# A change to a kernel

A Trainium2 kernel in raw Bass. Each change is traced through the code before it is run; then its result is given, and at the end why.

## The inputs

From the reference program:

~~~python
kernel_name = 'mk_adj_preln_d2_adj_r2_09d77f'
~~~

The reference program's inputs, by name, type and shape:

~~~text
x: float32 [32, 256, 128]
adj: float32 [256, 256]
L0_gnn_W: float32 [128, 128]
L0_gnn_a: float32 [256, 1]
L1_gnn_Wg0: float32 [128, 128]
L1_gnn_bg0: float32 [128]
L1_gnn_Wg1: float32 [128, 128]
L1_gnn_bg1: float32 [128]
L1_gnn_Wih: float32 [4, 512, 128]
L1_gnn_Whh: float32 [4, 512, 128]
L1_gnn_bih: float32 [4, 512]
L1_gnn_bhh: float32 [4, 512]
~~~

## The kernel

This version passes the check below. Parts that the changes do not touch are left out, as marked.

~~~python
import concourse.bass as bass
from concourse import mybir
from contextlib import ExitStack
def preln_gat_gcn_lstm_kernel(
    nc: bass.Bass,
    x: bass.AP,
    adj: bass.AP,
    adj_t: bass.AP,
    w_gat: bass.AP,
    w_gat_t: bass.AP,
    a_gat: bass.AP,
    w_gcn0: bass.AP,
    b_gcn0: bass.AP,
    w_gcn1: bass.AP,
    b_gcn1: bass.AP,
    w_ih_t: bass.AP,
    w_hh_t: bass.AP,
    b_ih_t: bass.AP,
    b_hh_t: bass.AP,
    out: bass.AP,
):
    fp32 = mybir.dt.float32
    fp32r = mybir.dt.float32r
    ALU = mybir.AluOpType
    ACT = mybir.ActivationFunctionType
    B, N, D = x.shape
    P = 128
    assert D == P and N == 2 * P
    TILES = B * N // P
    PAIRS = B // 2
    NODES = B * N
    QUARTER = TILES // 4
    X_GROUPS = [(0, 4), (4, 4), (8, 8)] + [(c * QUARTER, QUARTER) for c in range(1, 4)]
    FIRST = 3
    PN = 2 * N
    EPS = 1e-5
    SLOPE = 0.2
    SLOPE_RATIO = SLOPE / (1.0 - SLOPE)
    MASKED = -1e30
    SKIPS = 4
    GCN_LOADS = 8
    GATES = 4
    I, F, G, O = range(GATES)
    x_v = x.rearrange("b (u p) f -> p (b u) f", p=P)
    out_v = out.rearrange("b (u p) f -> p (b u) f", p=P)
    ctx = ExitStack()
    with ctx:
        def sb(name, shape, dt=fp32):
            return ctx.enter_context(nc.sbuf_tensor(name, shape, dt))
        def sem(name):
            return ctx.enter_context(nc.semaphore(name))
        xs = sb("xs", [P, TILES, D])
        with ExitStack() as first_skips:
            wl_of = [[first_skips.enter_context(nc.sbuf_tensor(f"wl_{part}0", [P, 2, 2, GATES * D], fp32r))]
                     for part in ("hi", "lo")]
        result0 = sb("result0", [P, 2, 8 * N])
        for part, name in zip(wl_of, ("hi", "lo")):
            part.append(sb(f"wl_{name}1", [P, 2, 2, GATES * D], fp32r))
        work = sb("work", [P, 8192])
        s_hi = sb("s_hi", [P, 4, 512], fp32r)
        s_lo = sb("s_lo", [P, 4, 512], fp32r)
        v_norm = sb("v_norm", [P, 4, D])
        with ExitStack() as raw:
            adj_raw = raw.enter_context(nc.sbuf_tensor("adj_raw", [P, 2, N], fp32))
            adjT_raw = raw.enter_context(nc.sbuf_tensor("adjT_raw", [P, 2, N], fp32))
# ... lines 66 to 89 left out
        stats = sb("stats", [P, 2, TILES, 6])
# ... lines 91 to 103 left out
        with ExitStack() as early:
            def sb_early(name, shape):
                return early.enter_context(nc.sbuf_tensor(name, shape, fp32))
# ... lines 107 to 113 left out
        with ExitStack() as parts_end:
            h_lo = parts_end.enter_context(nc.sbuf_tensor("h_lo", [P, NODES], fp32r))
# ... lines 116 to 118 left out
        R_C, R_TC, R_IG, R_H = 4, 5, 6, 7
        RUN = [0, 22, 43]
        RUNS = [22, 21, 21]
        def one_row(r):
            return lw[:, 1, r, :]
        ps = ctx.enter_context(nc.psum_tensor("ps", [P, 8, 512], fp32))
# ... lines 125 to 129 left out
        x_in = [sem(f"x_in{c}") for c in range(len(X_GROUPS))]
# ... lines 131 to 149 left out
        stats_ok = sem("stats_ok")
        ln_ok = sem("ln_ok")
# ... lines 152 to 168 left out
        a_x1 = sem("a_x1")
# ... lines 170 to 194 left out
        BESIDE = 4
        TURNED = 4 + F
        def ticks(eng, depth, unroll, body, first=0, beside=None, lag=0):
            def alive(t):
                return lambda s: 0 <= t - s < PAIRS
            lead = depth + 1 + (PAIRS - depth - 1) % unroll
            for t in range(first, lead):
                body(t, t, alive(t))
            with eng.Fori(0, (PAIRS - lead) // unroll) as it:
                for k in range(unroll):
                    body(it * unroll + (lead + k), lead + k, lambda s: True)
            for t in range(PAIRS, PAIRS + depth):
                body(t, t, alive(t))
                u = t - PAIRS - lag
                if beside and 0 <= u < BESIDE:
                    beside(u, u, alive(u))
        def after(eng, s, n, least=0):
            if not isinstance(n, int) or n > least:
                eng.wait_ge(s, n)
        ROUNDS = ([(2, 8 * i, 8 * i + 4) for i in range(B // 8)]
                  + [(3, (16 * i, u), (16 * i, u + 1)) for i in range(B // 16) for u in (0, 2)]
                  + [(4, 16 * i, 16 * i + 8) for i in range(B // 16)])
        LAST = 4
        END = len(ROUNDS) - 1
        WITHIN = PAIRS // 2
        SUMMED = [8, 9, 15]
        HALVED = [12, 13, 15, 14]
        def added(q):
            if q in SUMMED:
                return e_out, SUMMED.index(q) + 1
            return d_out, q + 1 - sum(e < q for e in SUMMED)
        def bank_out(q):
            if q < WITHIN:
                k, par = divmod(q, 2)
                return 4 * par + F if k == 0 else 4 * (1 - par) + I
            return [G, F, O, I][q - WITHIN] if q < WITHIN + 4 else q - WITHIN
        def steps_of(r):
            return ROUNDS[r][0]
        def chunk_of(r, par):
            return ROUNDS[r][1 + par]
        def cols_of(r, par):
            if steps_of(r) == 3:
                return 16 * (RUNS[0] if chunk_of(r, par)[1] == 0 else RUNS[1])
            return 512
        def gates_of(p):
            return GATES * p - 1
        def parts_of(p):
            return p - 1 if p == LAST else p
        gate_base, act_base, h_base, part_base, fc_base = [0], [0], [0], [0], [0]
        for p, _, _ in ROUNDS:
# ... lines 245 to 250 left out
        def acts_before(r, k):
            return act_base[r] + (0 if k == 0 else GATES + 5 * (k - 1))
# ... lines 253 to 265 left out
        def like_window(buf2d, r, par):
            cols = cols_of(r, par)
            w = P if steps_of(r) != 3 else cols // 8
            return buf2d[:, 0:cols].rearrange("f (c m) -> f c m", m=w)
        result_of = [result[:, i, :] for result in (result0, result1) for i in range(2)]
        def wl(part, p, m):
            return wl_of[part][(p - 1) // 2][:, (p - 1) % 2, m, :]
        block = ctx.enter_context(nc.Block())
        @block.sync
        def _(sp):
            for (lo, cnt), arrived in zip(X_GROUPS, x_in):
                sp.dma_start(xs[:, lo:lo + cnt, :], x_v[:, lo:lo + cnt, :]).then_inc(arrived, 16)
            sp.dma_start(wraw[:, 0], w_ih_t).then_inc(lstm_w_in, 16)
            sp.dma_start(wraw[:, 1], w_hh_t).then_inc(lstm_w_in, 16)
            sp.dma_start(wg_raw[:, 0], w_gcn0).then_inc(gcn_w_in, 16)
            sp.dma_start(wg_raw[:, 1], w_gcn1).then_inc(gcn_w_in, 16)
            sp.dma_start(bl_raw[:, 0], b_ih_t.rearrange("f s g -> f (s g)")).then_inc(gcn_w_in, 16)
            sp.dma_start(bl_raw[:, 1], b_hh_t.rearrange("f s g -> f (s g)")).then_inc(gcn_w_in, 16)
            sp.wait_ge(b_zero, 1)
            for r in (0, 32, 64):
                sp.dma_start(b_raw[r:r + 1, :], b_gcn0.rearrange("(o f) -> o f", o=1)).then_inc(gcn_w_in, 16)
            sp.dma_start(b1_col[:, :], b_gcn1.rearrange("(f o) -> f o", o=1)).then_inc(gcn_w_in, 16)
            def store(q, lo, hi):
                sp.wait_ge(*added(q))
                sp.dma_start(out_v[:, q * 4 + lo:q * 4 + hi, :], xs[:, q * 4 + lo:q * 4 + hi, :]).then_inc(stored, 16)
            for q in range(PAIRS - len(HALVED)):
                store(q, 0, 4)
            for q in HALVED:
                store(q, 0, 2)
            sp.wait_ge(stored, 16 * (PAIRS + len(HALVED)))
        @block.gpsimd
        def _(pool):
            n = 0
            def done(ins):
                nonlocal n
                n += 1
                ins.then_inc(pool_step, 1)
                pool.wait_ge(pool_step, n)
# ... lines 304 to 311 left out
            def norm_scale(which, lo, cnt):
# ... lines 313 to 324 left out
                done(nc.gpsimd.tensor_tensor(sc, a, half[:, 0:cnt], ALU.pow))
                nc.gpsimd.tensor_tensor(sh, c, sc, ALU.mult).then_inc(ln_ok, cnt // 4)
                pool.wait_ge(ln_ok, which * PAIRS + (lo + cnt) // 4)
            for c, (lo, cnt) in enumerate(X_GROUPS):
                if c < FIRST:
                    pool.wait_ge(ln_var, 2 * c + 2)
                    sc, sh = scale[:, 0, lo:lo + cnt], shift[:, 0, lo:lo + cnt]
                    done(nc.gpsimd.tensor_tensor(sc, ln_v[:, 0, lo:lo + cnt], half[:, 0:cnt], ALU.pow))
                    nc.gpsimd.tensor_tensor(sh, ln_v[:, 2, lo:lo + cnt], sc, ALU.mult).then_inc(ln_ok, cnt // 4)
                else:
                    pool.wait_ge(stats_ok, lo + cnt)
                    norm_scale(0, lo, cnt)
                if c == FIRST - 1:
# ... lines 338 to 343 left out
            for b in range(2):
                done(nc.gpsimd.tensor_copy(rs_parts[0:64, b], rs_full[0:64]))
                done(nc.gpsimd.tensor_copy(rs_parts[96:P, b], rs_full[96:P]))
                done(nc.gpsimd.tensor_tensor(rs_parts[64:96, b], rs_raw[64:96], rs_full[64:96], ALU.subtract))
            nc.gpsimd.nop().then_inc(rs_ok, 1)
            pool.wait_ge(gcn_w_in, GCN_LOADS * 16)
            done(nc.gpsimd.tensor_copy(wg_hi[:, :, :], wg_raw[:, :, :]))
            nc.gpsimd.tensor_tensor(wg_lo[:, :, :], wg_raw[:, :, :], wg_hi[:, :, :].bitcast(fp32), ALU.subtract)
            nc.gpsimd.tensor_copy(ident_r[:, :], ident[:, :])
            nc.gpsimd.tensor_tensor(bl[:, :], bl_raw[:, 0], bl_raw[:, 1], ALU.add)
            done(nc.gpsimd.tensor_copy(b_full[:, :].bitcast(fp32r), b_raw[:, :]))
            done(nc.gpsimd.tensor_copy(b0_parts[0:32], b_full[0:32]))
            done(nc.gpsimd.tensor_tensor(b0_parts[32:64], b_raw[32:64], b_full[32:64], ALU.subtract))
            done(nc.gpsimd.tensor_copy(b0_parts[64:P], b_full[64:P]))
            nc.gpsimd.nop().then_inc(b_ok, 1)
            pool.wait_ge(adjT_ok, 1)
            pool.wait_ge(adj_neg_ok, 1)
            for part, placed in ((adjT_hi, adjP_hi), (adjT_lo, adjP_lo)):
                by_t = part[:, :, 0:252].rearrange("p u (a q j) -> p u j q a", q=3, j=4)
                for u in range(2):
                    to = placed[:, u].rearrange("p (j m) -> p j m", j=4)
                    for q in range(3):
                        nc.gpsimd.tensor_copy(to[:, :, RUN[q]:RUN[q] + 21], by_t[:, u, :, q, :].bitcast(fp32))
                ins = nc.gpsimd.tensor_copy(placed.rearrange("p u (j m) -> p u j m", j=4)[:, :, :, 21],
                                            part[:, :, 252:256].bitcast(fp32))
            done(ins)
            nc.gpsimd.nop().then_inc(adjP_ok, 1)
            def split_weights(p, m, c):
                i, j = (p - 1) // 2, (p - 1) % 2
                g = slice(c * 2 * D, (c + 1) * 2 * D)
                done(nc.gpsimd.tensor_copy(wl_of[0][i][:, j, m, g], wraw[:, m, p - 1, g]))
                done(nc.gpsimd.tensor_tensor(wl_of[1][i][:, j, m, g], wraw[:, m, p - 1, g],
                                             wl_of[0][i][:, j, m, g].bitcast(fp32), ALU.subtract))
            pool.wait_ge(lstm_w_in, 32)
            split_weights(1, 0, 0)
            split_weights(1, 0, 1)
            nc.gpsimd.nop().then_inc(wl_ok, 1)
            def second_scale(c):
                pool.wait_ge(stats_ok, TILES + (c + 1) * QUARTER)
                norm_scale(1, c * QUARTER, QUARTER)
            def second_norm(q):
                if q == 0:
                    pool.wait_ge(a_T, PAIRS)
                else:
                    pool.wait_ge(b_lo[0], q)
                for k in range(4):
                    i = q * 4 + k
                    ins = nc.gpsimd.tensor_scalar(v_norm[:, k, :], xs[:, i, :], scale[:, 1, i:i + 1], shift[:, 1, i:i + 1],
                                                  ALU.mult, ALU.add)
                ins.then_inc(b_v, 1)
            second_scale(0)
            second_scale(1)
            pieces = [(p, m, c) for p in range(2, SKIPS + 1) for m in range(2) for c in range(2)]
            for q in range(PAIRS):
                second_norm(q)
                if q in (4, 6):
                    second_scale(q // 2)
                for n_, piece in enumerate(pieces):
                    if 7 + 3 * n_ // 4 == q:
                        split_weights(*piece)
            nc.gpsimd.nop().then_inc(wl_ok, 1)
        @block.scalar
        def _(act):
            act.dma_start(wt[:, :], w_gat_t).then_inc(gat_w_in, 16)
            act.dma_start(a12[:, :], a_gat).then_inc(gat_w_in, 16)
            act.dma_start(wext[:, 1:D + 1], w_gat).then_inc(wext_in, 16)
            act.dma_start(adj_raw[:, :, :], adj.rearrange("(u p) n -> p u n", p=P)).then_inc(adj_in, 16)
            act.dma_start(adjT_raw[:, :, :], adj_t.rearrange("(u p) n -> p u n", p=P)).then_inc(adjT_in, 16)
            act.wait_ge(ident_ok, 1)
            nc.scalar.activation(warm[:, :], ident[:, 0:1], ACT.Relu)
            def normalise(which, q, which_tiles, s_v):
                for k in which_tiles:
                    i = q * 4 + k
                    ins = nc.scalar.activation(v_norm[:, k, :],
                                               xs[:, bass.ds(i, 1), :].rearrange("p o f -> p (o f)"), ACT.Relu,
                                               scale=scale[:, which, bass.ds(i, 1)],
                                               bias=shift[:, which, bass.ds(i, 1)])
                ins.then_inc(s_v, 1)
            def first_norm(t, ph, live):
                if live(0):
                    if isinstance(t, int):
                        act.wait_ge(ln_ok, t + 1 if t < 7 else PAIRS)
                    after(act, a_T, t, 0)
                    normalise(0, t, range(4), a_v)
            def early_a(t, ph, live):
                if live(1):
                    act.wait_ge(a_W, t)
                    after(act, a_att, t - 4, 0)
                    nc.scalar.activation(
                        wh[:, (ph - 1) % 4, :, 0:D + 2].rearrange("p (b u) f -> p b u f", b=2),
                        psW.rearrange("p b (u f) -> p b u f", u=2), ACT.Copy).then_inc(a_wh, 1)
                if live(0):
                    act.wait_ge(a_T, t + 1)
                    after(act, a_S, t, 0)
                    nc.scalar.activation(hT[:, :], psT, ACT.Relu).then_inc(a_hT, 1)
                if live(2):
                    m = (ph - 2) % 4
                    act.wait_ge(a_bias, t - 1)
                    after(act, a_PT, t - 5, 0)
                    for k in range(4):
                        ins = nc.scalar.activation(prob[:, m, k], score[:, m, k], ACT.Exp, scale=1.0 - SLOPE,
                                                   bias=ebias[:, m, k:k + 1])
                    ins.then_inc(a_exp, 1)
            def late_a(t, ph, live):
                if live(3):
                    act.wait_ge(a_PT, t - 2)
                    after(act, a_att, t - 3, 0)
                    nc.scalar.activation(pT[:, :, :].rearrange("p k i -> p (k i)"),
                                         psPT.rearrange("p b n -> p (b n)"), ACT.Copy).then_inc(a_pT, 1)
            def phase_a(t, ph, live):
                behind = (t - 1, ph - 1, lambda s: live(s + 1))
                early_a(*behind)
                first_norm(t, ph, live)
                late_a(*behind)
                if isinstance(t, int) and t == 4:
                    act.wait_ge(rs_ps, 1)
                    nc.scalar.activation(rs_raw[:, :], ps[:, 7, 0:N], ACT.Copy).then_inc(rs_read, 1)
            act.wait_ge(ones_ok, 1)
            def phase_b(t, ph, live):
                if live(6):
                    act.wait_ge(one_cell, t - 5)
                    nc.scalar.activation(one_row(R_TC), one_row(R_C), ACT.Tanh).then_inc(one_act, 1)
                if live(5):
                    for j, g in enumerate((I, G, O)):
                        act.wait_ge(one_gate, t * 3 + (j + 1 - 15))
                        if g == O:
                            after(act, one_h, t - 5, 0)
                        nc.scalar.activation(one_row(g), ps[:, 4 + g, :], ACT.Tanh if g == G else ACT.Sigmoid,
                                             bias=bl[:, g:g + 1]).then_inc(one_act, 1)
                def part_hi(s):
                    if not live(s):
                        return
                    if s == 4:
                        dst = h_hi[:, bass.ds((t - 4) * PN, PN)]
                    else:
                        dst = s_hi[:, s, :]
                    if s == 3:
                        act.wait_ge(b_T, t - 2)
                    else:
                        act.wait_ge(b_mm[s], t - s + 1)
                    if s < 4:
                        after(act, b_mm[s + 1], t - s, 0)
                    nc.scalar.activation(dst, ps[:, TURNED if s == 3 else s - 1, :],
                                         ACT.Copy if s in (1, 3) else ACT.Relu).then_inc(b_hi[s], 1)
                part_hi(4)
                if live(3):
                    act.wait_ge(b_mm[3], t - 2)
                    after(act, b_T, t - 3, 0)
                    nc.scalar.activation(y1[:, :], ps[:, 2, :], ACT.Identity, bias=b1_col[:, 0:1]).then_inc(b_y, 1)
                part_hi(2)
                part_hi(3)
                part_hi(1)
            ticks(act, 5, 4, phase_a, beside=phase_b, lag=1)
            ticks(act, 6, 1, phase_b, first=BESIDE)
            act.wait_ge(wl_ok, 2)
            def cell_tanh(r, k, par):
                cols = cols_of(r, par)
                act.wait_ge(c_cell[par], h_base[r] + k + 1)
                nc.scalar.activation(lw[:, par, R_TC, 0:cols], lw[:, par, R_C, 0:cols], ACT.Tanh
                                     ).then_inc(c_act[par], 1)
            def gate(r, k, par, g):
                p, cols = steps_of(r), cols_of(r, par)
                j = ([I, G, O] if k == 0 else [I, G, F, O]).index(g)
                before = 0 if k == 0 else 3 + 4 * (k - 1)
                act.wait_ge(c_gate[par], gate_base[r] + before + j + 1)
                if k == 0 and g == O and r > 0:
                    act.wait_ge(c_h[par], h_base[r])
                nc.scalar.activation(lw[:, par, g, 0:cols], ps[:, 4 * par + g, 0:cols],
                                     ACT.Tanh if g == G else ACT.Sigmoid,
                                     bias=bl[:, (p - 1) * GATES + g:(p - 1) * GATES + g + 1]
                                     ).then_inc(c_act[par], 1)
            for r in range(len(ROUNDS)):
                p = steps_of(r)
                for g in (I, G, O):
# ... lines 518 to 521 left out
                else:
                    act.wait_ge(one_h, PAIRS)
                for g in (I, G, O):
                    gate(r, 0, 1, g)
                cell_tanh(r, 0, 1)
                for k in range(1, p):
                    for par in range(2):
                        for g in (I, G, F, O):
                            gate(r, k, par, g)
                        if (k, par) != (p - 1, 1):
                            cell_tanh(r, k, par)
            cell_tanh(len(ROUNDS) - 1, LAST - 1, 1)
            for n_, q in enumerate(SUMMED):
                act.wait_ge(e_sum, n_ + 1)
                nc.scalar.activation(xs[:, q * 4:q * 4 + 4, :].rearrange("p k f -> p (k f)"), ps[:, bank_out(q), :],
                                     ACT.Copy).then_inc(e_out, 1)
            for q in HALVED:
                act.wait_ge(*added(q))
                act.dma_start(out_v[:, q * 4 + 2:q * 4 + 4, :], xs[:, q * 4 + 2:q * 4 + 4, :]).then_inc(stored, 16)
        @block.vector
        def _(dve):
            def first_statistics(c, part=0):
                dve.wait_ge(x_in[c], 16)
                for k in range(min(8, X_GROUPS[c][1])):
                    i = X_GROUPS[c][0] + part * 8 + k
                    nc.vector.bn_stats(stats[:, 0, i, :], xs[:, i, :]).then_inc(stats_ok, 1)
            def first_variance(c):
                lo, cnt = X_GROUPS[c]
                st = stats[:, 0, lo:lo + cnt, :]
                me, qe, mo, qo = st[:, :, 1], st[:, :, 2], st[:, :, 4], st[:, :, 5]
                a, b, m, d = (ln_v[:, k, lo:lo + cnt] for k in range(4))
                dve.wait_ge(stats_ok, lo + cnt)
                nc.vector.tensor_tensor(b, me, mo, ALU.subtract).then_inc(ln_step, 1)
                nc.vector.tensor_tensor(a, qe, qo, ALU.add).then_inc(ln_step, 1)
                nc.vector.tensor_tensor(m, me, mo, ALU.add).then_inc(ln_step, 1)
                dve.wait_ge(ln_step, 5 * c + 1)
                nc.vector.scalar_tensor_tensor(d, b, 0.25, b, ALU.mult, ALU.mult).then_inc(ln_step, 1)
                dve.wait_ge(ln_step, 5 * c + 3)
                nc.vector.tensor_scalar(a, a, 1.0 / D, EPS, ALU.mult, ALU.add).then_inc(ln_step, 1)
                nc.vector.tensor_scalar(m, m, -0.5, None, ALU.mult).then_inc(ln_var, 1)
                dve.wait_ge(ln_step, 5 * c + 5)
                nc.vector.tensor_tensor(a, a, d, ALU.add).then_inc(ln_var, 1)
            for c in range(2):
                first_statistics(c)
                first_variance(c)
            dve.wait_ge(wa_ps, 1)
            nc.vector.tensor_scalar(wext[:, D + 1:D + 2], ps[:, 0, 0:1], -1.0, None, ALU.mult)
            nc.vector.tensor_scalar(wext[:, 0:1], ps[:, 0, 0:1], 1.0 - SLOPE, None, ALU.mult)
            nc.vector.tensor_copy(wa2[:, :], ps[:, 0, 1:2].to_broadcast([P, P])).then_inc(wa_ok, 1)
            first_statistics(2)
            first_variance(2)
            dve.wait_ge(adj_in, 16)
            nc.vector.tensor_scalar(adj_neg[:, :, :], adj_raw[:, :, :], 0.0, MASKED, ALU.is_equal, ALU.mult
                                    ).then_inc(adj_neg_ok, 1)
            def phase_a(t, ph, live):
                def statistics(k):
                    if live(5):
                        if k == 0:
                            dve.wait_ge(a_x1, (t - 5) * 2 + 2)
                        i = (t - 5) * 4 + k
                        nc.vector.bn_stats(stats[:, 1, bass.ds(i, 1), :].rearrange("p o s -> p (o s)"),
                                           xs[:, bass.ds(i, 1), :].rearrange("p o f -> p (o f)")
                                           ).then_inc(stats_ok, 1)
                for k in range(0):
                    statistics(k)
                def scores(k):
                    b, u, m = k // 2, k % 2, (ph - 1) % 4
                    return nc.vector.tensor_tensor_reduce(
                        out=score[:, m, k], in0=psS[:, b * N:(b + 1) * N], in1=adj_neg[:, u, :],
                        scale=SLOPE_RATIO, scalar=-3e38, op0=ALU.add, op1=ALU.max, accum_out=m2[:, m, k:k + 1])
                def row_maximum(k):
                    m = (ph - 2) % 4
                    if k == 0:
                        nc.vector.scalar_tensor_tensor(low[:, :], m2[:, m, :], -SLOPE / SLOPE_RATIO, wh[:, m, :, 0],
                                                       ALU.mult, ALU.add).then_inc(low_ok, 1)
                    elif k == 1:
                        dve.wait_ge(low_ok, t - 1)
                        nc.vector.scalar_tensor_tensor(ebias[:, m, :], m2[:, m, :], -1.0 / SLOPE_RATIO, low[:, :],
                                                       ALU.mult, ALU.min).then_inc(a_bias, 1)
                if isinstance(t, int) and t == 1:
                    dve.wait_ge(adj_neg_ok, 1)
                if live(1):
                    dve.wait_ge(a_S, t)
                for k in range(4):
                    if live(2):
                        row_maximum(k)
                    if live(1):
                        ins = scores(k)
                if live(1):
                    ins.then_inc(a_t, 1)
                for k in range(0, 2):
                    statistics(k)
                if live(1):
                    dve.wait_ge(a_wh, t)
                    dve.wait_ge(a_t, t)
                    for k in range(4):
                        m, b = (ph - 1) % 4, k // 2
                        ins = nc.vector.scalar_tensor_tensor(score[:, m, k], psS[:, b * N:(b + 1) * N],
                                                             wh[:, m, k, D + 1:D + 2], score[:, m, k], ALU.max, ALU.add)
                    ins.then_inc(a_z, 1)
                if live(4):
                    dve.wait_ge(a_att, t - 3)
                    pa = psA.rearrange("p b (u f) -> p b u f", u=2)
                    nc.vector.reciprocal(rinv[:, :].rearrange("p (b u) -> p b u", b=2),
                                         pa[:, :, :, D + 1]).then_inc(a_x1, 1)
                    for k in range(2, 4):
                        statistics(k)
                    dve.wait_ge(a_x1, (t - 4) * 2 + 1)
                    for k in range(4):
                        xt = xs[:, bass.ds((t - 4) * 4 + k, 1), :].rearrange("p o f -> p (o f)")
                        ins = nc.vector.scalar_tensor_tensor(xt, pa[:, k // 2, k % 2, 0:D], rinv[:, k:k + 1], xt,
                                                             ALU.mult, ALU.add)
                    ins.then_inc(a_x1, 1)
                else:
                    for k in range(2, 4):
                        statistics(k)
                if isinstance(t, int) and 1 <= t < 4:
                    for part in range(2):
                        first_statistics(FIRST + t - 1, part)
            def phase_b(t, ph, live):
                if live(6):
                    hi, lo = (h[:, bass.ds((t - 6) * PN, PN)] for h in (h_hi, h_lo))
                    dve.wait_ge(one_act, t * 4 - 20)
                    after(dve, one_lo, t - 6, 0)
                    o, tc = (one_row(n_).rearrange("p (b j m) -> p j b m", b=2, j=4) for n_ in (O, R_TC))
                    to = one_row(R_H).rearrange("p (j m) -> p j m", j=4)
                    for q in range(3):
                        run = slice(RUN[q], RUN[q] + RUNS[q])
                        run2 = slice(2 * RUN[q], 2 * (RUN[q] + RUNS[q]))
                        ins = nc.vector.tensor_tensor(to[:, :, run2].rearrange("p j (a b) -> p j b a", b=2),
                                                      o[:, :, :, run], tc[:, :, :, run], ALU.mult)
                    ins.then_inc(one_h, 1)
                    dve.wait_ge(one_h, t - 5)
                    nc.vector.tensor_copy(hi, one_row(R_H)).then_inc(one_hi, 1)
                if live(5):
                    dve.wait_ge(one_act, t * 4 - 18)
                    nc.vector.tensor_tensor(one_row(R_C), one_row(I), one_row(G), ALU.mult).then_inc(one_cell, 1)
                if live(6):
                    dve.wait_ge(one_hi, t - 5)
                    nc.vector.tensor_tensor(lo, one_row(R_H), hi.bitcast(fp32), ALU.subtract).then_inc(one_lo, 1)
                def part_lo(s):
                    if not live(s):
                        return
                    dve.wait_ge(b_hi[s], t - s + 1)
                    if s == 4:
                        hi = h_hi[:, bass.ds((t - 4) * PN, PN)]
                        dst = h_lo[:, bass.ds((t - 4) * PN, PN)]
                    else:
                        hi, dst = s_hi[:, s, :], s_lo[:, s, :]
                        after(dve, b_mm[s + 1], t - s, 0)
                    if s in (1, 3):
                        ins = nc.vector.tensor_tensor(dst, ps[:, TURNED if s == 3 else 0, :], hi.bitcast(fp32), ALU.subtract)
                    else:
                        ins = nc.vector.scalar_tensor_tensor(dst, ps[:, s - 1, :], 0.0, hi.bitcast(fp32), ALU.max,
                                                             ALU.subtract)
                    ins.then_inc(b_lo[s], 1)
                part_lo(4)
                part_lo(2)
                part_lo(3)
                if live(0):
                    v = v_norm[:, :, :].rearrange("p k f -> p (k f)")
                    dve.wait_ge(b_v, t + 1)
                    after(dve, b_mm[1], t, 0)
                    nc.vector.tensor_scalar(s_hi[:, 0, :], v, 0.0, None, ALU.max).then_inc(b_hi[0], 1)
                    dve.wait_ge(b_hi[0], t + 1)
                    nc.vector.scalar_tensor_tensor(s_lo[:, 0, :], v, 0.0, s_hi[:, 0, :].bitcast(fp32), ALU.max,
                                                   ALU.subtract).then_inc(b_lo[0], 1)
                part_lo(1)
            ticks(dve, 5, 4, phase_a, beside=phase_b)
            ticks(dve, 6, 1, phase_b, first=BESIDE)
            def row(r, par, n_):
                return lw[:, par, n_, 0:cols_of(r, par)]
            def acts(r, k, par, n_):
                dve.wait_ge(c_act[par], acts_before(r, k) + n_)
            def places(r, k, par):
                cols = cols_of(r, par)
                if k < steps_of(r) - 1:
                    return s_hi[:, par, 0:cols], s_lo[:, par, 0:cols], lambda v: v[:, 0:cols]
                return (window_cols(h_hi, r, par, k), window_cols(h_lo, r, par, k),
                        lambda v: like_window(v, r, par))
            def part_hi(r, k, par):
                hi, lo, shaped = places(r, k, par)
                acts(r, k, par, GATES if k == 0 else 5)
                nc.vector.tensor_tensor(hi, shaped(lw[:, par, O, :]), shaped(lw[:, par, R_TC, :]), ALU.mult
                                        ).then_inc(c_hi[par], 1)
            def full_h(r, k, par):
                nc.vector.tensor_tensor(row(r, par, R_H), row(r, par, O), row(r, par, R_TC), ALU.mult
                                        ).then_inc(c_h[par], 1)
            def part_lo(r, k, par):
                hi, lo, shaped = places(r, k, par)
                dve.wait_ge(c_hi[par], part_base[r] + k + 1)
                dve.wait_ge(c_h[par], h_base[r] + k + 1)
                nc.vector.tensor_tensor(lo, shaped(lw[:, par, R_H, :]), hi.bitcast(fp32), ALU.subtract
                                        ).then_inc(c_lo[par], 1)
            def to_result(r, par, k, ins_of):
                to = result_of[chunk_of(r, par) // 8].rearrange("f (c b t) -> f c b t", c=4, b=2)
                for q in range(3):
                    run = slice(2 * RUN[q], 2 * (RUN[q] + RUNS[q]))
                    ins = ins_of(to[:, :, :, 4 * q + k:N:12],
                                 lambda v: v[:, :, run].rearrange("f c (a b) -> f c b a", b=2))
                return ins
            def result_h(r, par):
                acts(r, LAST - 1, par, 5)
                o, tc = (like_window(lw[:, par, n_, :], r, par) for n_ in (O, R_TC))
                to_result(r, par, LAST - 1, lambda to, part: nc.vector.tensor_tensor(to, part(o), part(tc), ALU.mult)
                          ).then_inc(c_h[par], 1)
            def join(r, k, par):
                hi, lo = (window_cols(h, r, par, k).bitcast(fp32) for h in (h_hi, h_lo))
                to_result(r, par, k, lambda to, part: nc.vector.tensor_tensor(to, part(hi), part(lo), ALU.add))
            def cell(r, k, par):
                c, ig = row(r, par, R_C), row(r, par, R_IG)
                acts(r, k, par, 2)
                if k == 0:
                    nc.vector.tensor_tensor(c, row(r, par, I), row(r, par, G), ALU.mult).then_inc(c_cell[par], 1)
                    return
                nc.vector.tensor_tensor(ig, row(r, par, I), row(r, par, G), ALU.mult).then_inc(c_ig[par], 1)
                acts(r, k, par, 3)
                nc.vector.tensor_tensor(c, row(r, par, F), c, ALU.mult).then_inc(c_fc[par], 1)
                if (k, par) != (steps_of(r) - 1, 1) or r == END:
                    cell_sum(r, k, par)
            def cell_sum(r, k, par):
                c, ig = row(r, par, R_C), row(r, par, R_IG)
                dve.wait_ge(c_ig[par], fc_base[r] + k)
                dve.wait_ge(c_fc[par], fc_base[r] + k)
                nc.vector.tensor_tensor(c, c, ig, ALU.add).then_inc(c_cell[par], 1)
            def add_pair(q):
                dve.wait_ge(d_T, added(q)[1])
                xq = xs[:, q * 4:q * 4 + 4, :].rearrange("p k f -> p (k f)")
                nc.vector.tensor_tensor(xq, ps[:, bank_out(q), :], xq, ALU.add).then_inc(d_out, 1)
# ... lines 751 to 792 left out
        def _(pe):
            def turns(n_):
                pe.wait_ge(ident_ok, 1)
                for k in range(n_):
                    nc.tensor.transpose(ps[:, 7, (k % 4) * P:(k % 4 + 1) * P], ident[:, :], ident[:, :])
# ... lines 798 to 803 left out
            def adj_row_sums():
                pe.wait_ge(ones_ok, 1)
                pe.wait_ge(adjT_ok, 1)
                for j in range(4):
                    u, part = j % 2, (adjT_hi, adjT_lo)[j // 2]
                    ins = nc.tensor.matmul(ps[:, 7, 0:N], ones[:, :], part[:, u, :], start=(j == 0), stop=(j == 3))
                ins.then_inc(rs_ps, 1)
            def phase_a(t, ph, live):
                if isinstance(t, int) and t == 3:
                    adj_row_sums()
                def w_h():
                    after(pe, a_wh, t - 1, 0)
                    for k in range(4):
                        ins = nc.tensor.matmul(psW[:, k // 2, (k % 2) * (D + 2):(k % 2 + 1) * (D + 2)],
                                               hT[:, k * P:(k + 1) * P], wext[:, :], start=True, stop=True)
                    ins.then_inc(a_W, 1)
                def s_row():
                    after(pe, a_z, t - 1, 0)
                    nc.tensor.matmul(psS, wa2[:, :], hT[:, :], start=True, stop=True).then_inc(a_S, 1)
                if live(1):
                    pe.wait_ge(a_hT, t)
                    first, second = (s_row, w_h) if isinstance(t, int) and t == 1 else (w_h, s_row)
                    first()
                    second()
                if live(0):
                    pe.wait_ge(a_v, t + 1)
                    after(pe, a_hT, t, 0)
                    for k in range(4):
                        ins = nc.tensor.transpose(psT[:, k * P:(k + 1) * P], v_norm[:, k, :], ident[:, :])
                    ins.then_inc(a_T, 1)
                if live(4):
                    if isinstance(t, int) and t == 4:
                        pe.wait_ge(rs_read, 1)
                    pe.wait_ge(a_pT, t - 3)
                    after(pe, a_x1, (t - 4) * 2, 0)
                    for b in range(2):
                        for ui in range(2):
                            for uj in range(2):
                                ins = nc.tensor.matmul(psA[:, b, ui * (D + 2):(ui + 1) * (D + 2)],
                                                       pT[:, 2 * b + uj, ui * P:(ui + 1) * P],
                                                       wh[:, (ph - 4) % 4, 2 * b + uj, 1:D + 3],
                                                       start=(uj == 0), stop=(uj == 1))
                    ins.then_inc(a_att, 1)
                if live(3):
                    pe.wait_ge(a_exp, t - 2)
                    after(pe, a_pT, t - 3, 0)
                    for k in range(4):
                        b, ui = k // 2, k % 2
                        for uj in range(2):
                            ins = nc.tensor.transpose(psPT[:, b, uj * N + ui * P:uj * N + (ui + 1) * P],
                                                      prob[:, (ph - 3) % 4, k, uj * P:(uj + 1) * P], ident[:, :])
                    ins.then_inc(a_PT, 1)
            def product(dst, w, v, start, stop):
                for n_, (a, b) in enumerate(((w[0], v[0]), (w[1], v[0]), (w[0], v[1]))):
                    ins = nc.tensor.matmul(dst, a, b, start=start and n_ == 0, stop=stop and n_ == 2)
                return ins
            def parts(s):
                return s_hi[:, s, :], s_lo[:, s, :]
            def weights(p, m, g):
                c = slice(g * D, (g + 1) * D)
                return wl(0, p, m)[:, c], wl(1, p, m)[:, c]
            def gate_of_window(r, k, par, g, stop):
                v = (window_cols(h_hi, r, par, k), window_cols(h_lo, r, par, k))
                return product(like_window(ps[:, 4 * par + g, :], r, par), weights(steps_of(r), 0, g), v, True, stop)
            def phase_b(t, ph, live):
                if live(5):
                    if isinstance(t, int) and t == 5:
                        pe.wait_ge(a_pT, PAIRS)
                        pe.wait_ge(a_x1, 2 * PAIRS)
                        pe.wait_ge(wl_ok, 1)
                    if isinstance(t, int) and t == PAIRS + 4:
                        pe.wait_ge(wl_ok, 2)
                        for s in range(1, 4):
                            pe.wait_ge(b_lo[s], PAIRS)
                        pe.wait_ge(one_lo, 4)
                        for g in (I, G):
                            gate_of_window(0, 0, 0, g, True).then_inc(c_gate[0], 1)
                    pe.wait_ge(b_lo[4], t - 4)
                    after(pe, one_act, t * 4 - 21, 0)
                    c = bass.ds((t - 5) * PN, PN)
                    for g in (I, G, O):
                        w = slice(g * D, (g + 1) * D)
                        product(ps[:, 4 + g, :], (wl(0, 1, 0)[:, w], wl(1, 1, 0)[:, w]), (h_hi[:, c], h_lo[:, c]),
                                True, True).then_inc(one_gate, 1)
                def turned():
                    if not live(3):
                        return
                    if isinstance(t, int) and t == 3:
                        pe.wait_ge(a_pT, PAIRS)
                    pe.wait_ge(b_y, t - 2)
                    after(pe, b_lo[3], t - 3, 0)
                    for k in range(4):
                        ins = nc.tensor.transpose(ps[:, TURNED, k * P:(k + 1) * P], y1[:, k * P:(k + 1) * P], ident[:, :])
                    ins.then_inc(b_T, 1)
                for s in (4, 3, 2, 1):
                    if s == 1:
                        turned()
                    if not live(s):
                        continue
                    after(pe, b_y if s == 3 else b_lo[s], t - s, 0)
                    if isinstance(t, int) and t == s:
                        pe.wait_ge((a_hT, a_wh, a_wh, a_z)[s - 1], PAIRS)
                    pe.wait_ge(b_lo[s - 1], t - s + 1)
                    hi, lo = parts(s - 1)
                    if isinstance(t, int) and t == 2 and s == 2:
                        pe.wait_ge(b_ok, 1)
                    if isinstance(t, int) and t == 4 and s == 4:
                        pe.wait_ge(adjP_ok, 1)
                    a_hi, a_lo = (adjP_hi, adjP_lo) if s == 4 else (adjT_hi, adjT_lo)
                    if s == 2:
                        product(ps[:, s - 1, :], (wg_hi[:, 0, :], wg_lo[:, 0, :]), (hi, lo), True, False)
                        if isinstance(t, int) and t == 2:
                            pe.wait_ge(rs_ok, 1)
                        ins = nc.tensor.matmul(ps[:, s - 1, :], b0_parts[:, :], rs_parts[:, :, :].rearrange("p b n -> p (b n)"),
                                               start=False, stop=True)
                    elif s == 3:
                        ins = product(ps[:, s - 1, :], (wg_hi[:, 1, :], wg_lo[:, 1, :]), (hi, lo), True, True)
                    else:
                        for b in range(2):
                            for u in range(2):
                                c = slice((2 * b + u) * P, (2 * b + u + 1) * P)
                                ins = product(ps[:, s - 1, b * N:(b + 1) * N], (hi[:, c], lo[:, c]),
                                              (a_hi[:, u, :], a_lo[:, u, :]), u == 0, u == 1)
                    ins.then_inc(b_mm[s], 1)
            ticks(pe, 4, 4, phase_a, beside=phase_b)
            ticks(pe, 6, 1, phase_b, first=BESIDE)
            def transpose_pair(q):
                for k in range(4):
                    c = (4 * (q % 4) + k) * P
                    ins = nc.tensor.transpose(ps[:, bank_out(q), k * P:(k + 1) * P], result_of[q // 4][:, c:c + P],
                                              ident[:, :])
                ins.then_inc(d_T, 1)
            for r in range(len(ROUNDS)):
                p = steps_of(r)
                if r == 0:
                    pe.wait_ge(wl_ok, 2)
                    for s in range(1, 5):
                        pe.wait_ge(b_lo[s], PAIRS)
                if p == 2:
                    pe.wait_ge(one_lo, 4 * r + 4)
# ... lines 944 to 947 left out
                for k in range(p):
                    for par in range(2):
                        cols = cols_of(r, par)
                        gates = [I, G, O] if k == 0 else [I, G, F, O]
                        if r == 0 and k == 0 and par == 1:
                            pe.wait_ge(one_act, 4 * PAIRS - 1)
                        seen = [I, G, O] if k == 1 else [I, G, F, O]
                        a_n = acts_before(r, k) - 1
                        for g in gates:
                            if (r, k, par) == (0, 0, 0) and g in (I, G):
                                continue
                            if g in seen and (r, k) != (0, 0):
                                pe.wait_ge(c_act[par], a_n - (len(seen) - seen.index(g)) + 1)
                            if r == END and (k, g) == (1, F):
                                pe.wait_ge(d_out, par + 1)
# ... lines 963 to 986 left out
            def residual(q):
                nc.tensor.matmul(ps[:, bank_out(q), :], ident[:, :], xs[:, q * 4:q * 4 + 4, :].rearrange("p k f -> p (k f)"),
                                 start=True, stop=False)
            def sum_pair(q):
                for k in range(4):
                    c = (4 * (q % 4) + k) * P
                    ins = nc.tensor.matmul(ps[:, bank_out(q), k * P:(k + 1) * P], result_of[q // 4][:, c:c + P],
                                           ident[:, :], start=False, stop=(k == 3))
                ins.then_inc(e_sum, 1)
# ... lines 996 to 1011 left out
def kernel(x, adj, L0_gnn_W, L0_gnn_a, L1_gnn_Wg0, L1_gnn_bg0, L1_gnn_Wg1, L1_gnn_bg1, L1_gnn_Wih, L1_gnn_Whh,
# ... lines 1013 to 1028 left out
    for name, a in ins.items():
        arrays[f"in_{name}"] = a
        args.append(nc.dram_tensor(f"in_{name}", a.shape, mybir.dt.from_np(a.dtype), kind="ExternalInput").ap())
    args.append(nc.dram_tensor("result", x.shape, mybir.dt.from_np(x.dtype), kind="ExternalOutput").ap())
# ... lines 1033 to 1036 left out
~~~

## The check

Each version is built for the chip and then run in the instruction-level simulator with its race detector on. The run must end, and the outputs must be finite and agree with the reference within bounds. A version can fail by a data race, a semaphore race, a deadlock, NaN or inf, wrong values, a read of memory that it has not written, or a refusal by the build. The simulator fills memory that was never written with NaN and refuses most reads of bytes that still belong to an earlier tile.

## Change 1, to the kernel above

~~~diff
--- before.py
+++ after.py
@@ -30,8 +30,10 @@
     PAIRS = B // 2
     NODES = B * N
     QUARTER = TILES // 4
-    X_GROUPS = [(0, 4), (4, 4), (8, 8)] + [(c * QUARTER, QUARTER) for c in range(1, 4)]
+    X_GROUPS = [(0, 4), (4, 4), (8, 8), (16, 8), (24, 8), (32, QUARTER), (48, QUARTER)]
     FIRST = 3
+    SHARES = [8, 10, 10, 5, 5, 5, 5]
+    AGAIN = len(SHARES) + 1
     PN = 2 * N
     EPS = 1e-5
     SLOPE = 0.2
@@ -392,12 +394,11 @@
                                                   ALU.mult, ALU.add)
                 ins.then_inc(b_v, 1)
             second_scale(0)
-            second_scale(1)
             pieces = [(p, m, c) for p in range(2, SKIPS + 1) for m in range(2) for c in range(2)]
             for q in range(PAIRS):
                 second_norm(q)
-                if q in (4, 6):
-                    second_scale(q // 2)
+                if q in (0, 4, 6):
+                    second_scale(max(1, q // 2))
                 for n_, piece in enumerate(pieces):
                     if 7 + 3 * n_ // 4 == q:
                         split_weights(*piece)
@@ -540,11 +541,22 @@
                 act.dma_start(out_v[:, q * 4 + 2:q * 4 + 4, :], xs[:, q * 4 + 2:q * 4 + 4, :]).then_inc(stored, 16)
         @block.vector
         def _(dve):
-            def first_statistics(c, part=0):
-                dve.wait_ge(x_in[c], 16)
-                for k in range(min(8, X_GROUPS[c][1])):
-                    i = X_GROUPS[c][0] + part * 8 + k
+            def first_statistics(tiles):
+                for i in tiles:
+                    for c, (lo, _) in enumerate(X_GROUPS):
+                        if lo == i:
+                            dve.wait_ge(x_in[c], 16)
                     nc.vector.bn_stats(stats[:, 0, i, :], xs[:, i, :]).then_inc(stats_ok, 1)
+            def group(c):
+                return range(X_GROUPS[c][0], X_GROUPS[c][0] + X_GROUPS[c][1])
+            def second_statistics(q, which_tiles):
+                if 0 in which_tiles:
+                    dve.wait_ge(a_x1, q * 2 + 2)
+                for k in which_tiles:
+                    i = q * 4 + k
+                    nc.vector.bn_stats(stats[:, 1, bass.ds(i, 1), :].rearrange("p o s -> p (o s)"),
+                                       xs[:, bass.ds(i, 1), :].rearrange("p o f -> p (o f)")
+                                       ).then_inc(stats_ok, 1)
             def first_variance(c):
                 lo, cnt = X_GROUPS[c]
                 st = stats[:, 0, lo:lo + cnt, :]
@@ -562,28 +574,25 @@
                 dve.wait_ge(ln_step, 5 * c + 5)
                 nc.vector.tensor_tensor(a, a, d, ALU.add).then_inc(ln_var, 1)
             for c in range(2):
-                first_statistics(c)
+                first_statistics(group(c))
                 first_variance(c)
             dve.wait_ge(wa_ps, 1)
             nc.vector.tensor_scalar(wext[:, D + 1:D + 2], ps[:, 0, 0:1], -1.0, None, ALU.mult)
             nc.vector.tensor_scalar(wext[:, 0:1], ps[:, 0, 0:1], 1.0 - SLOPE, None, ALU.mult)
             nc.vector.tensor_copy(wa2[:, :], ps[:, 0, 1:2].to_broadcast([P, P])).then_inc(wa_ok, 1)
-            first_statistics(2)
+            first_statistics(group(2))
             first_variance(2)
             dve.wait_ge(adj_in, 16)
             nc.vector.tensor_scalar(adj_neg[:, :, :], adj_raw[:, :, :], 0.0, MASKED, ALU.is_equal, ALU.mult
                                     ).then_inc(adj_neg_ok, 1)
             def phase_a(t, ph, live):
-                def statistics(k):
-                    if live(5):
-                        if k == 0:
-                            dve.wait_ge(a_x1, (t - 5) * 2 + 2)
-                        i = (t - 5) * 4 + k
-                        nc.vector.bn_stats(stats[:, 1, bass.ds(i, 1), :].rearrange("p o s -> p (o s)"),
-                                           xs[:, bass.ds(i, 1), :].rearrange("p o f -> p (o f)")
-                                           ).then_inc(stats_ok, 1)
-                for k in range(0):
-                    statistics(k)
+                def statistics(lo, hi):
+                    if isinstance(t, int) and t < AGAIN:
+                        if t > 0:
+                            done = X_GROUPS[FIRST][0] + sum(SHARES[:t - 1])
+                            first_statistics(range(done + lo, done + min(hi, SHARES[t - 1])))
+                    elif live(AGAIN):
+                        second_statistics(t - AGAIN, range(lo, min(hi, 4)))
                 def scores(k):
                     b, u, m = k // 2, k % 2, (ph - 1) % 4
                     return nc.vector.tensor_tensor_reduce(
@@ -609,8 +618,7 @@
                         ins = scores(k)
                 if live(1):
                     ins.then_inc(a_t, 1)
-                for k in range(0, 2):
-                    statistics(k)
+                statistics(0, 2)
                 if live(1):
                     dve.wait_ge(a_wh, t)
                     dve.wait_ge(a_t, t)
@@ -624,8 +632,7 @@
                     pa = psA.rearrange("p b (u f) -> p b u f", u=2)
                     nc.vector.reciprocal(rinv[:, :].rearrange("p (b u) -> p b u", b=2),
                                          pa[:, :, :, D + 1]).then_inc(a_x1, 1)
-                    for k in range(2, 4):
-                        statistics(k)
+                    statistics(2, 4)
                     dve.wait_ge(a_x1, (t - 4) * 2 + 1)
                     for k in range(4):
                         xt = xs[:, bass.ds((t - 4) * 4 + k, 1), :].rearrange("p o f -> p (o f)")
@@ -633,11 +640,11 @@
                                                              ALU.mult, ALU.add)
                     ins.then_inc(a_x1, 1)
                 else:
-                    for k in range(2, 4):
-                        statistics(k)
-                if isinstance(t, int) and 1 <= t < 4:
-                    for part in range(2):
-                        first_statistics(FIRST + t - 1, part)
+                    statistics(2, 4)
+                if isinstance(t, int) and t < AGAIN:
+                    statistics(4, max(SHARES))
+                if isinstance(t, int) and t == PAIRS + 4:
+                    second_statistics(PAIRS - 3, range(4))
             def phase_b(t, ph, live):
                 if live(6):
                     hi, lo = (h[:, bass.ds((t - 6) * PN, PN)] for h in (h_hi, h_lo))
@@ -687,6 +694,8 @@
                     nc.vector.scalar_tensor_tensor(s_lo[:, 0, :], v, 0.0, s_hi[:, 0, :].bitcast(fp32), ALU.max,
                                                    ALU.subtract).then_inc(b_lo[0], 1)
                 part_lo(1)
+                if isinstance(t, int) and t in (BESIDE, BESIDE + 1):
+                    second_statistics(PAIRS - 2 + t - BESIDE, range(4))
             ticks(dve, 5, 4, phase_a, beside=phase_b)
             ticks(dve, 6, 1, phase_b, first=BESIDE)
             def row(r, par, n_):
~~~

### Trace

1. The hunks, in order.
- X_GROUPS goes from six groups to seven: the old (16,16) becomes (16,8) and (24,8). `x_in` has one semaphore more. SHARES and `AGAIN = len(SHARES) + 1` are new names.
- Pool: `second_scale(1)` moves from before the pair loop to after `second_norm(0)`; it touches `stats_ok`, `ln_ok`, `scale`, `shift`.
- DVE helpers: `first_statistics` takes a range of tiles; `group` and `second_statistics` are new; they touch `x_in`, `a_x1`, `stats`, `stats_ok`.
- DVE preamble: the calls now pass `group(c)`.
- DVE `phase_a`: `statistics(lo, hi)` does first statistics for t below AGAIN and second statistics later; the old block at ticks 1 to 3 is gone; pair PAIRS-3 is added at t == PAIRS+4.
- DVE `phase_b`: the last two pairs are handled at t = 4 and 5.

2. Sizes. The literal groups end with (48, QUARTER), and the old (c * QUARTER, QUARTER) for c = 1..3 must agree, so QUARTER = 16, TILES = 64, B = 32, PAIRS = 16. Then sum(SHARES) = 8+10+10+5+5+5+5 = 48, which covers tiles 16 to 63. AGAIN = 8.

3. Tick ranges. `ticks(dve, 5, 4, phase_a, ...)` and the ACT call with depth 5 and unroll 4 give lead = 6 + (10 % 4) = 8. Integer ticks are 0..7, the Fori covers 8..15, and integers 16..20 follow. So the first-statistics branch runs exactly in the unrolled ticks 1..7, and the register ticks take the `elif live(AGAIN)` branch, with t-8 at least 0. At t = 0 nothing is issued, as `if t > 0` says.

4. Are all second statistics issued once? Ticks 8..20 handle pairs 0..12. At t = 20, pair 13 is added. `phase_b` at t = 4, 5 handles 14 and 15; the beside calls have u = 0..3 and the later `ticks(dve, 6, 1, phase_b, first=BESIDE)` starts at 4, so neither repeats. Waits on `a_x1` of q*2+2: for pair 13 that is 28, reached by DVE itself in tick 17; for pairs 14 and 15, in ticks 18 and 19. Each is behind an earlier instruction of the same queue, so these waits close. At t = 20 `live(4)` is false and the else branch issues tiles 2 and 3, so no tile is lost.

5. First statistics by tick: cumulative `stats_ok` after preamble is 16, then after ticks 1..7: 24, 34, 44, 49, 54, 59, 64. Does every `x_in` get waited on? The starts 16, 24, 32 and 48 occur as tile numbers in ticks 1, 2, 2 and 4, and `if lo == i` waits at each before reading.

6. Pool's consumption: `pool.wait_ge(stats_ok, lo + cnt)` at 24, 32, 48, 64, followed by `norm_scale(0, lo, cnt)`, whose tail adds cnt // 4 to `ln_ok`. The values reach 6, 8, 12, 16. Part of `norm_scale` is left out; its printed tail shows the increment and a wait that matches it. `ln_ok` of 16 therefore needs `stats_ok` of 64.

7. Who waits on `ln_ok`? ACT's `first_norm`: `act.wait_ge(ln_ok, t + 1 if t < 7 else PAIRS)`. At t = 4 and 5 it wants 5 and 6, which needs 24 statistics, from DVE tick 1. At t = 6 it wants 7, which needs 32, from DVE tick 2. Those close. At t = 7 it wants 16, hence all 64 statistics, the last of which sits in DVE tick 7. Formerly tiles 16 to 63 were done in ticks 1 to 3, far ahead. Can DVE tick 7 finish while ACT is held in its tick 7?

8. DVE tick 7 by hand. done = 16 + 43 = 59, share 5. Order of the printed lines: `dve.wait_ge(a_S, 7)`, row maxima and scores, `statistics(0, 2)` for tiles 59 and 60, then `dve.wait_ge(a_wh, t)` with t = 7, then the z updates, `dve.wait_ge(a_att, 4)`, the reciprocal, `statistics(2, 4)` for tiles 61 and 62, the x update, and `statistics(4, max(SHARES))` for tile 63. So at the `a_wh` wait `stats_ok` is 61, three short.

9. ACT's count of `a_wh`. `phase_a(t)` calls `early_a` with t-1, then `first_norm(t)`, then `late_a`. In `early_a`, `live(1)` first holds at its argument 1 (ACT tick 2), and each call adds one, so after ACT tick k the count is k-1. In ACT tick 7, `early_a(6)` leaves `a_wh` = 6. The seventh increment is in `early_a(7)`, which is ACT tick 8, the first Fori trip, behind `first_norm(7)` on ACT's strict FIFO queue.

10. Is there another source of `a_wh`? The only printed increment is the `.then_inc(a_wh, 1)` in `early_a`. It handles pair 6 from `psW`, which PE writes; ACT must copy it. The pool's `ln_ok` cannot jump either: `second_scale` comes after the group loop, and needs 80 statistics.

11. The cycle: ACT `first_norm(7)` waits `ln_ok` 16; Pool waits `stats_ok` 64; DVE holds at 61 waiting `a_wh` 7; `a_wh` 7 comes from ACT behind `first_norm(7)`. The `a_att` 4 wait in step 8 closes it a second time: it needs `a_pT` 4 from `late_a(6)`, which also follows `first_norm(7)` in ACT tick 7. No timing breaks this.

12. Remaining places. The moved `second_scale(1)`: `max(1, 0)` = 1, and q = 4, 6 give 2 and 3, so each chunk is scaled once; it waits `stats_ok` 96. `second_norm(1)` uses chunk 0, already scaled. New operands are the same bn_stats forms as before. One extra semaphore and no added buffer.

13. Weighing: the waits and counts in steps 7 to 10 are all printed, and the hang is met on every schedule, before any second-layer statistics. No data race or wrong value is found ahead of it. The forecast is a deadlock among ACT, Pool and DVE at tick 7.

Verdict before the run: it deadlocks (chance of passing: 3 in 100).

### Result

The version deadlocked.

~~~text
DeadlockException: Deadlock detected!
simulate(): machine quiescent with 14 timeline(s) still parked — deadlock:
  Core 0: DVE waits for ACT, ACT waits for PL, PL waits for DVE.
  The program has branches, so an instruction said to be still to come may never run.
  Core 0: DVE is stuck at I-1946 (EventSemaphore, just before kernel.py:627): a_wh (Sem136) is 6 and must be >= 7. ACT I-600 (Activation, kernel.py:433) would add 1, but comes 11 instructions after I-579, where ACT is stuck; 5 more instructions would add to it.
  Core 0: ACT is stuck at I-579 (EventSemaphore, just before kernel.py:418)
~~~

## Trying a fix

Steps 7 to 11 found this fault: the message has DVE stuck on `a_wh` at 6 of 7, with ACT parked at I-579 before I-600. `first_norm` must ask only for its own pair's scale, and keep asking inside the `Fori`, so both guard and count change.

~~~diff
--- before.py
+++ after.py
@@ -423,6 +423,5 @@
             def first_norm(t, ph, live):
                 if live(0):
-                    if isinstance(t, int):
-                        act.wait_ge(ln_ok, t + 1 if t < 7 else PAIRS)
+                    act.wait_ge(ln_ok, t + 1)
                     after(act, a_T, t, 0)
                     normalise(0, t, range(4), a_v)
~~~

ACT tick 7 now needs `ln_ok` 8, hence 32 statistics, from DVE tick 2. Ticks 8 to 11 need 48, reached in DVE tick 4; ticks 12 to 15 need 64, from DVE tick 7. Each precedes the DVE wait that depends on it. Pool waits on its own `ln_ok` increments in `norm_scale`, which orders later ones. The new risks are the register-valued wait, though its neighbours use that form, and a hidden second-layer fault. Chance of passing: 88 in 100.

The patched version passed the check.

The run confirms that the ring of waits is gone, that the register-valued wait builds, and that the moved second-layer statistics and scales pass too; the patched version was not run on a chip. The patch cures the fault. It keeps the whole change and the spread of `SHARES`, and adds one `ln_ok` wait to each loop body of `first_norm`. The word "must" in the try is too strict: `SHARES` that issued all 48 tiles by DVE tick 6 would also open the ring, since that tick needs ACT only up to `early_a(6)`, which comes before `first_norm(7)`. That form was not run.

## Why change 1 failed

A wait closes only if its producer can reach the count without passing a wait that depends on the waiting engine's later instructions. ACT's wait for the whole `PAIRS` at t = 7 broke that rule once `SHARES` moved the last statistics into DVE tick 7.

The passing kernel had the same wait, but its DVE issued tiles 16 to 63 in ticks 1 to 3, whose waits need ACT no further than its tick 4.

A chip would likely hang too (not run): the debugging page of the Trainium skill lists unsatisfiable waits as a cause of hangs.

The trace in hindsight. The forecast was right, and by the real cause. Steps 7 to 9 decided it, and their counts hold. The second closure in step 11, through `a_att` 4 and `late_a(6)`, also holds, though DVE stops at `a_wh` first. Step 6 leans on `norm_scale`, partly left out, but its printed increment and wait suffice. The failing run did not reach the later moves of step 12; the patched version ran through them and passed.

To carry over. When work is spread over later ticks of a software pipeline, recheck every wait that counts this work, first those that ask for the whole total early: count the producer's progress at each of its own waits, and see whether any of those needs something that the waiting engine does only after its wait.
